# A change to a kernel

A Trainium2 kernel in raw Bass. Each change is traced through the code before it is run; then its result is given, and at the end why.

## The inputs

From the reference program:

~~~python
kernel_name = 'mk_xattn_seq_d1_seqx_r2_3ba68d'
~~~

The reference program's inputs, by name, type and shape:

~~~text
x: float32 [2, 2048, 512]
ctx_1024: float32 [2, 154, 512]
mask_BxS2_ik0: int32 [2, 154]
L0_xattn_ln0_w: float32 [512]
L0_xattn_ln0_b: float32 [512]
L0_xattn_qkv_w: float32 [1536, 512]
L0_xattn_sa_proj_w: float32 [512, 512]
L0_xattn_ln1_w: float32 [512]
L0_xattn_ln1_b: float32 [512]
L0_xattn_q_w: float32 [512, 512]
L0_xattn_k_w: float32 [512, 512]
L0_xattn_v_w: float32 [512, 512]
L0_xattn_ca_proj_w: float32 [512, 512]
L0_xattn_ln2_w: float32 [512]
L0_xattn_ln2_b: float32 [512]
L0_xattn_fc1_w: float32 [2048, 512]
L0_xattn_fc1_b: float32 [2048]
L0_xattn_fc2_w: float32 [512, 2048]
L0_xattn_fc2_b: float32 [512]
~~~

## The kernel

This version passes the check below. Parts that the changes do not touch are left out, as marked.

~~~python
import math
from contextlib import ExitStack
import concourse.bass as bass
from concourse import mybir
P = 128
ALU = mybir.AluOpType
ACT = mybir.ActivationFunctionType
F32 = mybir.dt.float32
F32R = mybir.dt.float32r
I32 = mybir.dt.int32
AX_X = mybir.AxisListType.X
HEAD_DIM = 32
HEADS_PER_GROUP = P // HEAD_DIM
TOK = 512
SUB = TOK // P
# ... lines 16 to 24 left out
    def sbuf(self, name, shape, dtype=F32):
        return self.stack.enter_context(self.nc.sbuf_tensor(f"{self.phase}_{name}", shape, dtype))
    def psum(self, name, shape):
        return self.stack.enter_context(self.nc.psum_tensor(f"{self.phase}_{name}", shape, F32))
    def sem(self, name):
        self.sems.append(self.nc.alloc_semaphore(f"{self.phase}_{name}"))
        return self.sems[-1]
# ... lines 32 to 435 left out
    second = first = 0
# ... lines 437 to 489 left out
def attention_phase(nc, name, q_t, k_t, v, out, keys, tiles_per_stage, mask_rows=None):
# ... lines 491 to 496 left out
    stages_per_group = tokens // batches // span
    groups = batches * groups_per_batch
    stages = groups * stages_per_group
    heads = HEADS_PER_GROUP
    scale = 1.0 / math.sqrt(HEAD_DIM)
    masked = mask_rows is not None
    base = 3 * HEAD_DIM
    score_rows = base + (2 if masked else 0)
    exp_rows = score_rows + 2
    long = keys >= TOK
    n_k = -(-keys // P)
# ... lines 508 to 518 left out
    ring = 3 if long else 2
    n_items = len(items)
    per_head = n_items // heads
# ... lines 522 to 524 left out
    p_slots = 8 if long else 4
# ... lines 526 to 530 left out
    n_sums = len(sum_ends)
# ... lines 532 to 546 left out
        at = 2 * sum_ends[p][1] + sum_lag
# ... lines 548 to 556 left out
    at = schedule.index(("first", n_parts - 1, 1))
# ... lines 558 to 564 left out
        at, (what, n, of) = schedule.index(after), job
# ... lines 566 to 573 left out
        last_sum = [job for job in schedule if job[0] == "add_up" and job[1] == (r + 1) * sums_per_tile - 1][0]
        of = last_sum[2]
# ... lines 576 to 589 left out
        what, number, of = job
# ... lines 591 to 600 left out
            if what == "second" and number == heads * (steps - n_k + tiles[-1]) + heads - 1:
                traffic.append((n, "k", j, of))
            if what == "weigh" and number == steps - n_k + tiles[-1]:
# ... lines 604 to 606 left out
    with ExitStack() as stack:
        m = Memory(nc, stack, name)
        k_move = m.sbuf("k_move", [P, heads, keys], F32R)
        k_hold = m.sbuf("k_hold", [P, heads, keys], F32R)
        q_hold = m.sbuf("q_hold", [P, heads, span], F32R)
        q_move = m.sbuf("q_move", [P, 2, heads, span], F32R)
        v_sb = m.sbuf("v_sb", [P, n_k, P])
        expo = m.sbuf("expo", [P, p_slots, heads, TOK])
        pair_sum = m.sbuf("pair_sum", [P, pair_slots, heads, TOK])
# ... lines 616 to 619 left out
        max_high = m.sbuf("max_high", [n_max, P], F32R)
        max_low = m.sbuf("max_low", [n_max, P], F32R)
# ... lines 622 to 625 left out
        first = m.psum("first", [P, ring, TOK])
        second = m.psum("second", [P, ring, TOK])
# ... lines 628 to 632 left out
        k_move_loaded = [m.sem(f"k_move_loaded{h}") for h in range(len(head_sets))]
        k_hold_loaded = [m.sem(f"k_hold_loaded{j}") for j in range(len(sets))]
        v_loaded = [m.sem(f"v_loaded{j}") for j in range(len(sets))]
        q_hold_loaded = [m.sem(f"q_hold_loaded{h}") for h in range(len(head_sets))]
        q_move_loaded = m.sem("q_move_loaded")
        max_loaded = m.sem("max_loaded")
        first_done = m.sem("first_done")
        first_read = m.sem("first_read")
# ... lines 641 to 643 left out
        second_done = m.sem("second_done")
# ... lines 645 to 647 left out
        total_done = m.sem("total_done")
# ... lines 649 to 651 left out
        mean_done = m.sem("mean_done")
        out_stored = [m.sem(f"out_stored{u}") for u in range(2)]
        waits_passed = m.sem("waits_passed")
        def ge(eng, sem, value, alone=False):
            if isinstance(value, int) and value <= 0:
                return
            if alone and not isinstance(value, int):
                wait_alone(eng, sem, value, waits_passed)
            else:
                eng.wait_ge(sem, value)
        k_count = 16 * (3 + masked)
        n_constants = 2 + masked
        with nc.Block() as block:
            @block.sync
            def _(sp):
                def stacked(dst, src, parts, rows, cols, sem):
                    for j, part in enumerate(parts):
                        sp.dma_start(dst[j * HEAD_DIM:(j + 1) * HEAD_DIM].bitcast(F32),
                                     src[part, rows, cols].rearrange("(a d) t -> d a t", d=HEAD_DIM)).then_inc(sem, 16)
                def group_of(g):
                    return g // groups_per_batch, g % groups_per_batch
                def mask_of(b, n_heads, k0, n):
                    return mask_rows[b, :, k0:k0 + n].unsqueeze(1).to_broadcast([2, n_heads, n])
                def load_k_move(g, h):
                    b, group = group_of(g)
                    a, n = head_sets[h][0], len(head_sets[h])
                    stacked(k_move[:, a:a + n], k_t, (0, 0, 1), bass.ds(group * P + a * HEAD_DIM, n * HEAD_DIM),
                            bass.ds(b * keys, keys), k_move_loaded[h])
                    if masked:
                        sp.dma_start(k_move[base:base + 2, a:a + n].bitcast(F32), mask_of(b, n, 0, keys)).then_inc(
                            k_move_loaded[h], 16)
                def load_k_hold(g, j):
                    b, group = group_of(g)
                    k0, n = sets[j][0] * width, len(sets[j]) * width
                    stacked(k_hold[:, :, k0:k0 + n], k_t, (0, 0, 1), bass.ds(group * P, P),
                            bass.ds(b * keys + k0, n), k_hold_loaded[j])
                    if masked:
                        sp.dma_start(k_hold[base:base + 2, :, k0:k0 + n].bitcast(F32), mask_of(b, heads, k0, n)).then_inc(
                            k_hold_loaded[j], 16)
# ... lines 691 to 696 left out
                def query_slice(i, r=0, n=span):
                    b, group = group_of(i // stages_per_group)
                    return group, bass.ds(b * (tokens // batches) + (i % stages_per_group) * span + r * TOK, n)
                def load_q_hold(i, h):
                    group, cols = query_slice(i)
                    a, n = head_sets[h][0], len(head_sets[h])
                    stacked(q_hold[:, a:a + n], q_t, (0, 1, 0), bass.ds(group * P + a * HEAD_DIM, n * HEAD_DIM), cols,
                            q_hold_loaded[h])
                def load_q_move(i):
                    group, cols = query_slice(i)
                    stacked(q_move[:, i % 2], q_t, (0, 1, 0), bass.ds(group * P, P), cols, q_move_loaded)
                def load_max(i):
                    ge(sp, first_read, n_reads * (i + 1), alone=True)
                    for row, src in ((score_rows, max_high), (score_rows + 1, max_low)):
                        sp.dma_start(q_move[row:row + 1, i % 2].rearrange("o a (s t) -> o (a s) t", t=P).bitcast(F32),
                                     src[:].bitcast(F32)).then_inc(max_loaded, 16)
                def store_out(i, r):
                    n = i * r_tiles + r
                    ge(sp, mean_done, n + 1, alone=True)
                    group, cols = query_slice(i, r, TOK)
                    sp.dma_start(out[bass.ds(group * P, P), cols], mean[:, r % n_acc]).then_inc(out_stored[r % n_acc], 16)
                def stage(i, g, qt):
# ... lines 719 to 721 left out
                    new_next = (qt + 1) % stages_per_group == 0 and not last
                    new_after = (qt + 2) % stages_per_group == 0 and not last2
                    after = (i + 2) // stages_per_group if isinstance(i, int) or stages_per_group == 1 else g + 1
# ... lines 725 to 754 left out
                for h in range(len(head_sets)):
# ... lines 756 to 758 left out
                    sp.wait_ge(first_done, per_head * (head_sets[h][-1] + 1))
# ... lines 760 to 775 left out
                for u in range(n_acc):
                    sp.wait_ge(out_stored[u], 16 * stages * r_tiles // n_acc)
            @block.gpsimd
            def _(pool):
                make_identity(nc, pool, identity, ident_done)
                pool.wait_ge(ident_done, 2)
                nc.gpsimd.memset(k_hold[base:base + 4].bitcast(F32), -1.0).then_inc(second_constants, 1)
                for u in range(2):
                    pool.wait_ge(second_constants, u + 1)
                    nc.gpsimd.memset(q_move[base:base + 4, u].bitcast(F32), 1.0).then_inc(second_constants, 1)
                pool.wait_ge(second_constants, 3)
                def add_pairs(i):
                    for n, (what, p) in enumerate(pool_ops):
                        if what == "pair":
# ... lines 790 to 794 left out
                            nc.gpsimd.tensor_tensor(pair_sum[0:width, p % pair_slots], expo[0:width, t % p_slots],
                                                    expo[0:width, (t + 1) % p_slots], ALU.add).then_inc(pool_done, 1)
                        else:
                            a, b = sum_ends[p]
                            ge(pool, pool_done, len(pool_ops) * i + n)
                            nc.gpsimd.tensor_tensor(pair_sum[0:width, a % pair_slots], pair_sum[0:width, a % pair_slots],
                                                    pair_sum[0:width, b % pair_slots], ALU.add).then_inc(pool_done, 1)
# ... lines 802 to 805 left out
            def _(pe):
                def first_pass(i, part):
                    n, half = part // parts, part % parts
                    a, s, k0 = items[n]
# ... lines 810 to 824 left out
                    if half == parts - 1:
                        mm.then_inc(first_done, 1)
                def turn_max(i):
                    ge(pe, row_max_done, i + 1)
                    nc.tensor.transpose(first[0:n_turned, 0, 0:P], row_max[:], identity[:]).then_inc(turned, 1)
                def second_pass(i, n):
                    t, a = n // heads, n % heads
                    r, k = t // n_k, t % n_k
                    if a == 0 and r == 0:
                        for j, tiles in enumerate(sets):
                            if k == tiles[0]:
                                ge(pe, k_hold_loaded[j], k_count * (i // stages_per_group + 1))
                    if n == 0:
                        ge(pe, q_move_loaded, 48 * (i + 1))
                        ge(pe, max_loaded, 32 * (i + 1))
                    held = n - ring if n >= ring else (heads * steps - 1 - n) // ring * ring + n - heads * steps
                    ge(pe, exp_done, heads * steps * i + held + 1)
                    nc.tensor.matmul(second[0:width, n % ring], k_hold[0:exp_rows, a, k * width:(k + 1) * width],
                                     q_move[0:exp_rows, i % 2, a, r * TOK:(r + 1) * TOK],
                                     start=True, stop=True).then_inc(second_done, 1)
                def weigh(i, t):
                    r, k = t // n_k, t % n_k
                    if r == 0:
                        for j, tiles in enumerate(sets):
                            if k == tiles[0]:
                                ge(pe, v_loaded[j], 16 * (i // stages_per_group + 1))
                    if k == 0:
                        ge(pe, weighted_read, i * r_tiles + r - n_acc + 1)
                    ge(pe, exp_done, heads * (steps * i + t) + heads)
                    for a in range(heads):
                        cols = slice(a * HEAD_DIM, (a + 1) * HEAD_DIM)
                        mm = nc.tensor.matmul(weighted[cols, r % n_acc], v_sb[0:width, k, cols],
                                              expo[0:width, t % p_slots, a], start=k == 0, stop=k == n_k - 1)
                    mm.then_inc(weighted_done, 1)
                def add_up(i, p):
                    r, k = p // sums_per_tile, p % sums_per_tile
                    a, b = sum_ends[p]
                    op = pool_ops.index(("sum", p) if b > a else ("pair", a))
                    slot = a % pair_slots
                    if k == 0:
                        ge(pe, sums_read, i * r_tiles + r - n_acc + 1)
                    ge(pe, pool_done, len(pool_ops) * i + op + 1)
                    for a in range(heads):
                        cols = slice(a * HEAD_DIM, (a + 1) * HEAD_DIM)
                        mm = nc.tensor.matmul(total[cols, r % n_acc], ones[0:width], pair_sum[0:width, slot, a],
                                              start=k == 0, stop=k == sums_per_tile - 1)
                    mm.then_inc(total_done, 1)
# ... lines 872 to 938 left out
            def _(dve):
                if masked:
                    nc.vector.memset(q_hold[base:base + 2].bitcast(F32), 1.0).then_inc(first_constants, 1)
# ... lines 942 to 944 left out
                def maxima(i, n):
                    a, s, k0 = items[n]
                    ge(dve, first_done, n_items * i + n + 1)
                    if long:
# ... lines 949 to 951 left out
                        nc.vector.tensor_reduce(part_max[:, a * r_tiles * SUB + s, k:k + 1], first[:, n % ring],
                                                AX_X, ALU.max).then_inc(first_read, 1)
                    else:
                        if n == 0:
                            ge(dve, turned, i)
                        at = a * r_tiles * SUB + s
                        nc.vector.tensor_reduce(
                            row_max[:, at:at + 2], first[:, n % ring, 0:2 * keys].rearrange("p (s k) -> p s k", k=keys),
                            AX_X, ALU.max).then_inc(first_read if n < n_items - 1 else row_max_done, 1)
                def split_max(i):
# ... lines 962 to 967 left out
                    nc.vector.tensor_copy(max_high[:], first[0:n_max, 0, 0:P]).then_inc(max_high_done, 1)
                    ge(dve, max_high_done, i + 1)
                    nc.vector.tensor_tensor(max_low[:], first[0:n_max, 0, 0:P], max_high[:].bitcast(F32),
                                            ALU.subtract).then_inc(first_read, 1 if long else 2)
                def divide(i, r, part):
                    n = i * r_tiles + r
                    if part < 2:
                        ge(dve, sums_read, n + 1)
                        ge(dve, mean_done, n)
                        cols = slice(part * (TOK // 2), (part + 1) * (TOK // 2))
                        nc.vector.reciprocal(inverse[:, cols], sums[:, cols]).then_inc(inverse_done, 1)
                    else:
# ... lines 980 to 983 left out
                        nc.vector.tensor_tensor(mean[:, u], unscaled[:], inverse[:], ALU.mult).then_inc(mean_done, 1)
# ... lines 985 to 1005 left out
                stage(stages - 1, True, False)
                for what, n, _ in tail:
                    if what == "divide":
                        for part in range(3):
                            divide(stages - 1, n, part)
def self_phase(nc, name, q_t, k_t, v, out, batches):
    tokens, features = q_t.shape[2], q_t.shape[1]
    keys = tokens // batches
    heads = HEADS_PER_GROUP
    groups_per_batch = features // P
    stages_per_group = keys // TOK
    groups = batches * groups_per_batch
    stages = groups * stages_per_group
    scale = 1.0 / math.sqrt(HEAD_DIM)
    base = 3 * HEAD_DIM
    exp_rows = base + 2
    n_k = keys // P
    n_items = heads * SUB * (keys // TOK)
    per_head = n_items // heads
    n_max = heads * SUB
    n_reads = n_items + 1
    n_seconds = heads * n_k
    blocks = n_k
    per_block = heads
    firsts_per_block = n_items // blocks
    ahead = per_head
    turn_after = 2
    ring = 3
# ... lines 1034 to 1043 stand in the diff
    def reads_until(i, n):
        if n < turn_after:
            return n_reads * i + n + (1 if isinstance(i, int) and i == 0 else 0)
        return n_reads * i + n + 1
    def reads_until_turned(i):
        if isinstance(i, int) and i == stages - 1:
            return n_reads * (i + 1)
        return n_reads * (i + 1) + turn_after
    def slot_free(i, slot, before):
        earlier = [n for n in range(before) if in_ring[n] == slot]
        turn = slot == turn_slot and before > turn_after
        if not earlier or (turn and earlier[-1] < turn_after):
            if turn:
                return reads_until_turned(i - 1) if not (isinstance(i, int) and i == 0) else 0
            if isinstance(i, int) and i == 0:
                return 0
            return reads_until(i - 1, [n for n in range(n_items) if in_ring[n] == slot][-1])
        return reads_until(i, earlier[-1])
    first_of = [[] for _ in range(blocks)]
    for n in range(n_items):
        at = n + ahead
# ... lines 1065 to 1074 stand in the diff
        half_sum = m.sbuf("half_sum", [P, 2, heads, TOK])
        ones = m.sbuf("ones", [P, HEAD_DIM])
        identity = m.sbuf("identity", [P, P])
        part_max = m.sbuf("part_max", [P, n_max, keys // TOK])
        row_max = m.sbuf("row_max", [P, n_max])
        max_high = m.sbuf("max_high", [n_max, P], F32R)
        max_low = m.sbuf("max_low", [n_max, P], F32R)
        unscaled = m.sbuf("unscaled", [P, TOK])
        mean = m.sbuf("mean", [P, TOK])
        first = m.psum("first", [P, ring, TOK])
        second = m.psum("second", [P, ring, TOK])
        weighted = m.psum("weighted", [P, TOK])
        total = m.psum("total", [P, TOK])
# ... lines 1088 to 1098 stand in the diff
        row_max_done = m.sem("row_max_done")
        turned = m.sem("turned")
        max_high_done = m.sem("max_high_done")
        second_done = m.sem("second_done")
        exp_done = m.sem("exp_done")
        pair_done = m.sem("pair_done")
        half_added = [m.sem(f"half_added{u}") for u in range(2)]
        weighted_done = m.sem("weighted_done")
        total_done = m.sem("total_done")
        weighted_read = m.sem("weighted_read")
        inverse_done = m.sem("inverse_done")
        mean_done = m.sem("mean_done")
        out_stored = m.sem("out_stored")
        waits_passed = m.sem("waits_passed")
        def ge(eng, sem, value, alone=False):
            if isinstance(value, int) and value <= 0:
                return
            if alone and not isinstance(value, int):
                wait_alone(eng, sem, value, waits_passed)
            else:
                eng.wait_ge(sem, value)
        with nc.Block() as block:
            @block.sync
            def _(sp):
                def stacked(dst, src, parts, rows, cols, sem):
                    for j, part in enumerate(parts):
                        sp.dma_start(dst[j * HEAD_DIM:(j + 1) * HEAD_DIM].bitcast(F32),
# ... lines 1126 to 1292 stand in the diff
                    for a in range(heads):
                        cols = slice(a * HEAD_DIM, (a + 1) * HEAD_DIM)
                        mm = nc.tensor.matmul(weighted[cols], v_sb[:, t, cols], expo[:, t % p_slots, a],
                                              start=t == 0, stop=t == n_k - 1)
                    mm.then_inc(weighted_done, 1)
# ... lines 1298 to 1344 stand in the diff
                    t, a = n // heads, n % heads
# ... lines 1346 to 1367 stand in the diff
                nc.vector.memset(ones[:], 1.0).then_inc(ones_done, 1)
                def maxima(i, n):
                    a, s, k0 = items[n]
                    ge(dve, first_done, n_items * i + n + 1)
                    if n == 0:
                        ge(dve, row_max_done, i)
                    k = k0 // TOK
                    nc.vector.tensor_reduce(part_max[:, a * SUB + s, k:k + 1], first[:, in_ring[n]], AX_X,
                                            ALU.max).then_inc(first_read, 1)
                    if n == n_items - 1:
                        ge(dve, first_read, reads_until(i, n))
                        ge(dve, turned, i)
                        nc.vector.tensor_reduce(row_max[:], part_max[:], AX_X, ALU.max).then_inc(row_max_done, 1)
                def split_max(i):
                    ge(dve, max_loaded, 32 * i)
                    ge(dve, turned, i + 1)
                    nc.vector.tensor_copy(max_high[:], first[0:n_max, turn_slot, 0:P]).then_inc(max_high_done, 1)
                    ge(dve, max_high_done, i + 1)
                    nc.vector.tensor_tensor(max_low[:], first[0:n_max, turn_slot, 0:P], max_high[:].bitcast(F32),
                                            ALU.subtract).then_inc(first_read, 1)
                def invert(i, part):
                    if part == 0:
                        ge(dve, total_done, n_sums * (i + 1))
                    cols = slice(part * (TOK // pieces), (part + 1) * (TOK // pieces))
                    nc.vector.reciprocal(total[:, cols], total[:, cols]).then_inc(inverse_done, 1)
                def divide(i):
                    ge(dve, inverse_done, pieces * (i + 1))
                    ge(dve, weighted_read, i + 1)
                    ge(dve, out_stored, 16 * i)
                    nc.vector.tensor_tensor(mean[:], total[:], unscaled[:], ALU.mult).then_inc(mean_done, 1)
                def period(i, with_last, with_next, with_after):
                    for j in range(blocks):
                        for at in range(per_block):
                            of, n = first_of[j][at]
                            if with_next if of == 1 else with_after:
# ... lines 1403 to 1411 stand in the diff
                for n in range(turn_after):
                    maxima(1, n)
                split_max(0)
                for n in range(turn_after, ahead):
                    maxima(1, n)
                period(0, False, True, True)
                with dve.Fori(1, stages - 2) as i:
                    period(i, True, True, True)
                period(stages - 2, True, True, False)
                period(stages - 1, True, False, False)
                for part in range(pieces):
                    invert(stages - 1, part)
                divide(stages - 1)
def context_phase(nc, ctx_t, mask, k_w, v_w, k_t, v, mask_rows):
    dim, keys = ctx_t.shape
    batches, batch_keys = mask.shape
    chunks = dim // P
    pieces = next(n for n in range(-(-keys // P), keys) if keys % n == 0)
    piece = keys // pieces
    assert keys <= TOK
    with ExitStack() as stack:
# ... lines 1433 to 1436 left out
        c_raw = m.sbuf("c_raw", [P, chunks, keys])
        c_high = m.sbuf("c_high", [P, chunks, keys], F32R)
        c_low = m.sbuf("c_low", [P, chunks, keys], F32R)
# ... lines 1440 to 1457 left out
        with nc.Block() as block:
            @block.sync
            def _(sp):
# ... lines 1461 to 1465 left out
                for part, src in ((0, bias_high), (1, bias_low)):
                    sp.dma_start(mask_rows[:, part], src[:].bitcast(F32)).then_inc(stored, 16)
                for g in range(chunks):
                    sp.wait_ge(result_ready, g + 1)
                    for part, src in ((0, k_high), (1, k_low)):
                        sp.dma_start(k_t[part, g * P:(g + 1) * P, :], src[:, g].bitcast(F32)).then_inc(stored, 16)
# ... lines 1472 to 1474 left out
                sp.wait_ge(stored, 16 * (2 + 2 * chunks + pieces))
            @block.scalar
            def _(act):
# ... lines 1478 to 1482 left out
                for g in range(chunks):
                    act.wait_ge(product_done, g + 1)
                    nc.scalar.activation(k_high[:, g], result[:, g, 0:keys], ACT.Copy).then_inc(k_high_done, 1)
            @block.vector
            def _(dve):
# ... lines 1488 to 1494 left out
                nc.vector.tensor_scalar(bias[:], mask_raw[:], -1.0, 1.0, ALU.mult, ALU.add).then_inc(bias_done, 1)
# ... lines 1496 to 1510 left out
            def _(pe):
                pe.wait_ge(split_done, 2)
                for g in range(chunks):
                    for c in range(chunks):
                        cols = slice(g * P, (g + 1) * P)
# ... lines 1516 to 1519 left out
                for n in range(pieces):
                    for c in range(chunks):
                        cols = slice(n * piece, (n + 1) * piece)
# ... lines 1523 to 1525 left out
def mlp_phase(nc, x_in, xn, w1, b1, w2, b2, out):
# ... lines 1527 to 1533 left out
    ring = 4
    slots = 2
    with ExitStack() as stack:
# ... lines 1537 to 1578 left out
        with nc.Block() as block:
            @block.sync
            def _(sp):
                x_view = x_in.rearrange("(t s p) d -> t p s d", p=P, s=SUB)
                out_view = out.rearrange("(t s p) d -> t p s d", p=P, s=SUB)
                def load_norm(t, u):
                    for part, to in ((0, xt_high), (1, xt_low)):
                        sp.dma_start(to[:, u].bitcast(F32), xn[part].rearrange("(c p) t -> p c t", p=P)[
                            :, :, bass.ds(t * TOK, TOK)]).then_inc(xn_loaded[u], 16)
                def load_x(t, u):
                    sp.dma_start(x[:, u], x_view[t]).then_inc(x_loaded[u], 16)
                def load_set(k):
# ... lines 1591 to 1593 left out
                    if k % 2 == 0:
                        src = w1.rearrange("(c p) n -> p c n", p=P)[:, :, j * per_set * P:(j + 1) * per_set * P]
                    else:
                        src = w2.rearrange("(k p) n -> p k n", p=P)[:, j * per_set:(j + 1) * per_set]
                    sp.dma_start(raw[:, k % 2], src).then_inc(w_loaded[k % 2], 16)
# ... lines 1599 to 1620 left out
            def _(pe):
                def first_product(t, u, j):
# ... lines 1623 to 1626 left out
                    if not (isinstance(t, int) and t == 0 and j < ring):
                        pe.wait_ge(gelu_done, steps * t + j - ring + 1)
                    cols = slice(j % per_set * P, (j % per_set + 1) * P)
# ... lines 1630 to 1634 left out
                def second_product(t, j):
# ... lines 1636 to 1638 left out
                    for s in range(SUB):
                        if j == 0 and not (isinstance(t, int) and t == 0):
                            pe.wait_ge(out_done, SUB * (t - 1) + s + 1)
                        cols = slice(s * P, (s + 1) * P)
# ... lines 1643 to 1657 left out
            def _(act):
# ... lines 1659 to 1664 left out
                def split_high(k):
                    act.wait_ge(w_loaded[k % 2], 16 * (k // 2 + 1))
                    to = w1_high if k % 2 == 0 else w2_high
                    nc.scalar.activation(to[:, k // 2], raw[:, k % 2], ACT.Copy).then_inc(w_high_done, 1)
# ... lines 1669 to 1678 left out
            def _(dve):
# ... lines 1680 to 1687 left out
                def add_bias(t, u):
                    dve.wait_ge(x_loaded[u], 16 * (t // 2 + 1))
                    for s in range(SUB):
                        nc.vector.tensor_tensor(x[:, u, s], x[:, u, s], b2_row[:], ALU.add).then_inc(bias_added, 1)
# ... lines 1692 to 1715 left out
def transformer_block(nc, x, ctx_t, mask, ln0_w, ln0_b, wq, wk, wv, sa_w, ln1_w, ln1_b, cq_w, ck_w, cv_w, ca_w,
# ... lines 1717 to 1721 left out
    q_t = scratch("q_t", [2, dim, tokens])
    k_t = scratch("k_t", [2, dim, tokens])
# ... lines 1724 to 1774 left out
~~~

## The check

Each version is built for the chip and then run in the instruction-level simulator with its race detector on. The run must end, and the outputs must be finite and agree with the reference within bounds. A version can fail by a data race, a semaphore race, a deadlock, NaN or inf, wrong values, a read of memory that it has not written, or a refusal by the build. The simulator fills memory that was never written with NaN and refuses most reads of bytes that still belong to an earlier tile.

## Change 1, to the kernel above

~~~diff
--- before.py
+++ after.py
@@ -1034,10 +1034,13 @@
     p_slots = 8
     pieces = 4
     k_set = n_k // 4
+    q_slots = 4
+    round_stages = 2 * stages_per_group
+    rounds = stages // round_stages
     n_pairs = n_k // 2
     n_sums = 2
-    adds_per_stage = n_pairs // 2 - 1
-    sums_after = {4: [(-1, 0), (-1, 1)]}
+    n_adds = n_pairs + 1
+    late_sum, early_sum, invert_from, max_sent = 4, 15, 5, 13
     items = [(a, s, k0) for a in range(heads) for s in range(SUB) for k0 in range(0, keys, TOK)]
     in_ring = [0, 1] + [(n + turn_after) % ring for n in range(turn_after, n_items)]
     turn_slot = turn_after % ring
@@ -1065,10 +1068,8 @@
         first_of[n // firsts_per_block].append((1, at) if at < n_items else (2, at - n_items))
     with ExitStack() as stack:
         m = Memory(nc, stack, name)
-        k_move = m.sbuf("k_move", [P, heads, keys], F32R)
-        k_hold = m.sbuf("k_hold", [P, heads, keys], F32R)
-        q_hold = m.sbuf("q_hold", [P, heads, TOK], F32R)
-        q_move = m.sbuf("q_move", [P, 2, heads, TOK], F32R)
+        k = m.sbuf("k", [P, 2, heads, keys], F32R)
+        q = m.sbuf("q", [P, q_slots, heads, TOK], F32R)
         v_sb = m.sbuf("v_sb", [P, n_k, P])
         expo = m.sbuf("expo", [P, p_slots, heads, TOK])
         pair_sum = m.sbuf("pair_sum", [P, 2, heads, TOK])
@@ -1088,11 +1089,10 @@
         ident_done = m.sem("ident_done")
         ones_done = m.sem("ones_done")
         rows_set = m.sem("rows_set")
-        k_move_loaded = [m.sem(f"k_move_loaded{a}") for a in range(heads)]
-        k_hold_loaded = [m.sem(f"k_hold_loaded{j}") for j in range(4)]
+        k_loaded = [m.sem(f"k_loaded{a}") for a in range(heads)]
         v_loaded = [m.sem(f"v_loaded{j}") for j in range(4)]
-        q_hold_loaded = [m.sem(f"q_hold_loaded{a}") for a in range(heads)]
-        q_move_loaded = m.sem("q_move_loaded")
+        q_first_loaded = [m.sem(f"q_first_loaded{a}") for a in range(heads)]
+        q_loaded = [m.sem(f"q_loaded{u}") for u in range(2)]
         max_loaded = m.sem("max_loaded")
         first_done = m.sem("first_done")
         first_read = m.sem("first_read")
@@ -1126,167 +1126,149 @@
                                      src[part, rows, cols].rearrange("(a d) t -> d a t", d=HEAD_DIM)).then_inc(sem, 16)
                 def group_of(g):
                     return g // groups_per_batch, g % groups_per_batch
-                def load_k_move(g, a):
+                def load_k(g, u, a):
                     b, group = group_of(g)
-                    stacked(k_move[:, a:a + 1], k_t, (0, 0, 1), bass.ds(group * P + a * HEAD_DIM, HEAD_DIM),
-                            bass.ds(b * keys, keys), k_move_loaded[a])
-                def load_k_hold(g, j):
-                    b, group = group_of(g)
-                    k0, n = j * k_set * P, k_set * P
-                    stacked(k_hold[:, :, k0:k0 + n], k_t, (0, 0, 1), bass.ds(group * P, P), bass.ds(b * keys + k0, n),
-                            k_hold_loaded[j])
+                    stacked(k[:, u, a:a + 1], k_t, (0, 0, 1), bass.ds(group * P + a * HEAD_DIM, HEAD_DIM),
+                            bass.ds(b * keys, keys), k_loaded[a])
                 def load_v(g, j):
                     b, group = group_of(g)
                     k0 = j * k_set
                     sp.dma_start(v_sb[:, k0:k0 + k_set],
                                  v[bass.ds(b * keys + k0 * P, k_set * P), bass.ds(group * P, P)]
                                  .rearrange("(k p) d -> p k d", p=P)).then_inc(v_loaded[j], 16)
-                def query_slice(i):
-                    b, group = group_of(i // stages_per_group)
-                    return group, bass.ds(b * keys + (i % stages_per_group) * TOK, TOK)
-                def load_q_hold(i, a):
-                    group, cols = query_slice(i)
-                    stacked(q_hold[:, a:a + 1], q_t, (0, 1, 0), bass.ds(group * P + a * HEAD_DIM, HEAD_DIM), cols,
-                            q_hold_loaded[a])
-                def load_q_move(i):
-                    group, cols = query_slice(i)
-                    stacked(q_move[:, i % 2], q_t, (0, 1, 0), bass.ds(group * P, P), cols, q_move_loaded)
-                def load_max(i):
-                    ge(sp, first_read, reads_until_turned(i), alone=True)
-                    for row, src in ((base, max_high), (base + 1, max_low)):
-                        sp.dma_start(q_move[row:row + 1, i % 2].rearrange("o a (s t) -> o (a s) t", t=P).bitcast(F32),
-                                     src[:].bitcast(F32)).then_inc(max_loaded, 16)
-                def store_out(i):
-                    ge(sp, mean_done, i + 1, alone=True)
-                    group, cols = query_slice(i)
+                def query_slice(r, c):
+                    b, group = group_of(2 * r + c // stages_per_group)
+                    return group, bass.ds(b * keys + c % stages_per_group * TOK, TOK)
+                def load_q(r, c):
+                    group, cols = query_slice(r, c)
+                    stacked(q[:, c % q_slots], q_t, (0, 1, 0), bass.ds(group * P, P), cols, q_loaded[c % 2])
+                def load_first_q(a):
+                    stacked(q[:, 0, a:a + 1], q_t, (0, 1, 0), bass.ds(a * HEAD_DIM, HEAD_DIM), bass.ds(0, TOK),
+                            q_first_loaded[a])
+                def store_out(r, c):
+                    ge(sp, mean_done, round_stages * r + c + 1, alone=True)
+                    group, cols = query_slice(r, c)
                     sp.dma_start(out[bass.ds(group * P, P), cols], mean[:]).then_inc(out_stored, 16)
-                def period(i, g, qt):
+                def period(r, c):
+                    i = round_stages * r + c
                     number = i if isinstance(i, int) else None
-                    has_next = number is None or number < stages - 1
-                    has_after = number is None or number < stages - 2
-                    new_next = (qt + 1) % stages_per_group == 0 and has_next
-                    new_after = (qt + 2) % stages_per_group == 0 and has_after
-                    after = (i + 2) // stages_per_group if number is not None else g + 1
-                    def heads_free(a):
-                        if has_after:
-                            ge(sp, first_done, n_items * (i + 1) + per_head * (a + 1), alone=True)
-                            load_q_hold(i + 2, a)
-                            if new_after:
-                                load_k_move(after, a)
-                    def k_free(j):
-                        if new_next:
-                            ge(sp, second_done, n_seconds * i + heads * k_set * (j + 1), alone=True)
-                            load_k_hold(g + 1, j)
+                    g, qt = 2 * r + c // stages_per_group, c % stages_per_group
+                    last_group = number is not None and number >= stages - stages_per_group
                     def v_free(j):
-                        if new_next:
+                        if qt == stages_per_group - 1 and not last_group:
                             ge(sp, weighted_done, n_k * i + k_set * (j + 1), alone=True)
                             load_v(g + 1, j)
-                    if has_next:
+                    if number is None or number < stages - 3:
                         ge(sp, second_done, n_seconds * i, alone=True)
-                        ge(sp, q_move_loaded, 48 * (i + 1), alone=True)
-                        load_q_move(i + 1)
-                    heads_free(0)
+                        ge(sp, q_loaded[(c + 1) % 2], 48 * (round_stages // 2 * r + (c + 2) // 2), alone=True)
+                        load_q(r, c + 3)
+                    if qt == 0 and not last_group:
+                        for a in range(heads):
+                            load_k(g + 1, (c // stages_per_group + 1) % 2, a)
                     if qt == 0 and number != 0:
                         ge(sp, weighted_done, n_k * i, alone=True)
                         load_v(g, 3)
-                    k_free(0)
-                    heads_free(1)
                     v_free(0)
                     if number != 0:
-                        store_out(i - 1)
-                    k_free(1)
-                    heads_free(2)
+                        store_out(r, c - 1)
                     v_free(1)
-                    k_free(2)
-                    heads_free(3)
-                    if has_next:
-                        load_max(i + 1)
                     v_free(2)
-                    k_free(3)
                 for a in range(heads):
-                    load_q_hold(0, a)
-                    load_k_move(0, a)
-                load_q_move(0)
-                sp.wait_ge(rows_set, 1)
+                    load_first_q(a)
+                    load_k(0, 0, a)
+                load_q(0, 1)
+                load_q(0, 2)
                 for j in range(4):
-                    load_k_hold(0, j)
                     load_v(0, j)
-                for a in range(heads):
-                    sp.wait_ge(first_done, per_head * (a + 1))
-                    load_q_hold(1, a)
-                sp.wait_ge(rows_set, 3)
-                load_max(0)
-                for qt in range(stages_per_group):
-                    period(qt, 0, qt)
-                with sp.Fori(1, groups - 1) as g:
-                    for qt in range(stages_per_group):
-                        period(g * stages_per_group + qt, g, qt)
-                for qt in range(stages_per_group):
-                    period((groups - 1) * stages_per_group + qt, groups - 1, qt)
-                store_out(stages - 1)
+                period(0, 0)
+                with sp.Fori(0, rounds - 1) as r:
+                    for c in range(1, round_stages + 1):
+                        period(r, c)
+                for c in range(1, round_stages):
+                    period(rounds - 1, c)
+                store_out(rounds - 1, round_stages - 1)
                 sp.wait_ge(out_stored, 16 * stages)
             @block.gpsimd
             def _(pool):
                 make_identity(nc, pool, identity, ident_done)
                 pool.wait_ge(ident_done, 2)
-                nc.gpsimd.memset(k_hold[base:base + 2].bitcast(F32), -1.0).then_inc(rows_set, 1)
                 for u in range(2):
-                    pool.wait_ge(rows_set, u + 1)
-                    nc.gpsimd.memset(q_move[base:base + 2, u].bitcast(F32), 0.0).then_inc(rows_set, 1)
-                pool.wait_ge(rows_set, 3)
-                def add_pair(i, p):
-                    u, t = p % 2, 2 * p
+                    ge(pool, rows_set, u)
+                    nc.gpsimd.memset(k[base:base + 2, u].bitcast(F32), -1.0).then_inc(rows_set, 1)
+                pool.wait_ge(rows_set, 2)
+                def add_pair(i, p, to):
+                    t = 2 * p
                     ge(pool, exp_done, n_seconds * i + heads * (t + 2))
-                    if 2 <= p < 4:
-                        ge(pool, total_done, n_sums * i)
-                        to = half_sum[:, u]
-                    else:
-                        ge(pool, half_added[u], 16 * (adds_per_stage * i + max(p // 2 - 1, 0)))
-                        to = pair_sum[:, u]
                     nc.gpsimd.tensor_tensor(to, expo[:, t % p_slots], expo[:, (t + 1) % p_slots], ALU.add).then_inc(
                         pair_done, 1)
-                def add_half(i, p):
-                    u = p % 2
-                    ge(pool, pair_done, n_pairs * i + p + 1)
+                def add_half(i, p, u, part):
+                    ge(pool, pair_done, n_adds * i + p + 1, alone=True)
                     pool.dma_start(half_sum[:, u].rearrange("p a t -> p (a t)"),
-                                   pair_sum[:, u].rearrange("p a t -> p (a t)"), accum_op=ALU.add).then_inc(
+                                   pair_sum[:, part].rearrange("p a t -> p (a t)"), accum_op=ALU.add).then_inc(
                         half_added[u], 16)
                 def add_pairs(i):
-                    for p in range(n_pairs):
-                        add_pair(i, p)
-                        if p >= 2:
-                            add_half(i, p)
+                    ge(pool, total_done, n_sums * i - 1)
+                    add_pair(i, 0, half_sum[:, 0])
+                    ge(pool, total_done, n_sums * i)
+                    add_pair(i, 1, half_sum[:, 1])
+                    ge(pool, half_added[1], 48 * i)
+                    add_pair(i, 2, pair_sum[:, 0])
+                    add_half(i, 2, 0, 0)
+                    ge(pool, pair_done, n_adds * i)
+                    add_pair(i, 3, pair_sum[:, 1])
+                    add_half(i, 3, 1, 1)
+                    ge(pool, half_added[0], 32 * i + 16)
+                    add_pair(i, 4, pair_sum[:, 0])
+                    add_half(i, 4, 0, 0)
+                    ge(pool, half_added[1], 48 * i + 16)
+                    add_pair(i, 5, pair_sum[:, 1])
+                    add_half(i, 5, 1, 1)
+                    ge(pool, half_added[0], 32 * i + 32)
+                    add_pair(i, 6, pair_sum[:, 0])
+                    ge(pool, half_added[1], 48 * i + 32, alone=True)
+                    add_half(i, 6, 1, 0)
+                    add_pair(i, 7, pair_sum[:, 1])
+                    ge(pool, half_added[1], 48 * i + 48)
+                    ge(pool, pair_done, n_adds * i + n_pairs)
+                    nc.gpsimd.tensor_tensor(half_sum[:, 1], half_sum[:, 1], pair_sum[:, 1], ALU.add).then_inc(
+                        pair_done, 1)
                 add_pairs(0)
                 with pool.Fori(1, stages) as i:
                     add_pairs(i)
             @block.tensor
             def _(pe):
-                def first_pass(i, n):
+                def first_pass(r, c, n):
+                    i = round_stages * r + c
                     a, s, k0 = items[n]
                     if n % per_head == 0:
-                        ge(pe, q_hold_loaded[a], 48 * (i + 1))
-                        ge(pe, k_move_loaded[a], 48 * (i // stages_per_group + 1))
+                        if isinstance(i, int) and i == 0:
+                            pe.wait_ge(q_first_loaded[a], 48)
+                        elif a == 0:
+                            ge(pe, q_loaded[c % 2], 48 * (round_stages // 2 * r + (c + 1) // 2))
+                        if c % stages_per_group == 0:
+                            ge(pe, k_loaded[a], 48 * (2 * r + c // stages_per_group + 1))
                     ge(pe, first_read, slot_free(i, in_ring[n], n))
-                    nc.tensor.matmul(first[:, in_ring[n]], q_hold[0:base, a, s * P:(s + 1) * P],
-                                     k_move[0:base, a, k0:k0 + TOK], start=True, stop=True).then_inc(first_done, 1)
+                    nc.tensor.matmul(first[:, in_ring[n]], q[0:base, c % q_slots, a, s * P:(s + 1) * P],
+                                     k[0:base, c // stages_per_group % 2, a, k0:k0 + TOK],
+                                     start=True, stop=True).then_inc(first_done, 1)
                 def turn_max(i):
                     ge(pe, first_read, slot_free(i + 1, turn_slot, turn_after))
                     ge(pe, row_max_done, i + 1)
                     nc.tensor.transpose(first[0:n_max, turn_slot, 0:P], row_max[:], identity[:]).then_inc(turned, 1)
-                def second_pass(i, n):
+                def second_pass(r, c, n):
+                    i = round_stages * r + c
                     t, a = n // heads, n % heads
-                    if a == 0 and t % k_set == 0:
-                        ge(pe, k_hold_loaded[t // k_set], 48 * (i // stages_per_group + 1))
                     if n == 0:
-                        ge(pe, q_move_loaded, 48 * (i + 1))
                         ge(pe, max_loaded, 32 * (i + 1))
                     held = n - ring if n >= ring else (n_seconds - 1 - n) // ring * ring + n - n_seconds
                     ge(pe, exp_done, n_seconds * i + held + 1)
-                    nc.tensor.matmul(second[:, n % ring], k_hold[0:exp_rows, a, t * P:(t + 1) * P],
-                                     q_move[0:exp_rows, i % 2, a], start=True, stop=True).then_inc(second_done, 1)
-                def weigh(i, t):
-                    if t % k_set == 0:
-                        ge(pe, v_loaded[t // k_set], 16 * (i // stages_per_group + 1))
+                    nc.tensor.matmul(second[:, n % ring],
+                                     k[0:exp_rows, c // stages_per_group % 2, a, t * P:(t + 1) * P],
+                                     q[0:exp_rows, c % q_slots, a], start=True, stop=True).then_inc(second_done, 1)
+                def weigh(r, c, t):
+                    i = round_stages * r + c
+                    if t % k_set == 0 and c % stages_per_group == 0:
+                        ge(pe, v_loaded[t // k_set], 16 * (2 * r + c // stages_per_group + 1))
                     if t == 0:
                         ge(pe, weighted_read, i)
                     ge(pe, exp_done, n_seconds * i + heads * (t + 1))
@@ -1298,47 +1280,53 @@
                 def add_up(i, n):
                     if n == 0:
                         ge(pe, mean_done, i)
-                    ge(pe, half_added[n], 16 * adds_per_stage * (i + 1))
+                        ge(pe, half_added[0], 32 * (i + 1))
+                    else:
+                        ge(pe, pair_done, n_adds * (i + 1))
                     for a in range(heads):
                         cols = slice(a * HEAD_DIM, (a + 1) * HEAD_DIM)
                         mm = nc.tensor.matmul(total[cols], ones[:], half_sum[:, n, a],
                                               start=n == 0, stop=n == n_sums - 1)
                     mm.then_inc(total_done, 1)
-                def batch(i, j, with_last, with_this):
-                    if j > 0 and with_this:
-                        weigh(i, j - 1)
-                    if j == 0 and with_last:
-                        weigh(i - 1, n_k - 1)
-                    for of, n in sums_after.get(j, ()):
-                        if with_this if of == 0 else with_last:
-                            add_up(i + of, n)
-                def period(i, with_last, with_next, with_after):
+                tiles_of = n_k // blocks
+                def batch(r, c, j, with_last, with_this):
+                    for t in range(tiles_of * (j - 1), tiles_of * j):
+                        if t >= 0 and with_this:
+                            weigh(r, c, t)
+                        if t < 0 and with_last:
+                            weigh(r, c - 1, t + n_k)
+                    if j == late_sum and with_last:
+                        add_up(round_stages * r + c - 1, 1)
+                    if j == early_sum and with_this:
+                        add_up(round_stages * r + c, 0)
+                def period(r, c, with_last, with_next, with_after):
                     for j in range(blocks):
                         for at in range(per_block):
                             of, n = first_of[j][at]
                             if with_next if of == 1 else with_after:
-                                first_pass(i + of, n)
+                                first_pass(r, c + of, n)
                             if of == 2 and n == turn_after - 1 and with_next:
-                                turn_max(i + 1)
-                            second_pass(i, j * per_block + at)
-                        batch(i, j, with_last, True)
+                                turn_max(round_stages * r + c + 1)
+                            second_pass(r, c, j * per_block + at)
+                        batch(r, c, j, with_last, True)
                 pe.wait_ge(ident_done, 2)
                 pe.wait_ge(ones_done, 1)
                 for n in range(n_items):
-                    first_pass(0, n)
+                    first_pass(0, 0, n)
                 for n in range(turn_after):
-                    first_pass(1, n)
+                    first_pass(0, 1, n)
                 turn_max(0)
                 for n in range(turn_after, ahead):
-                    first_pass(1, n)
-                pe.wait_ge(rows_set, 3)
-                period(0, False, True, True)
-                with pe.Fori(1, stages - 2) as i:
-                    period(i, True, True, True)
-                period(stages - 2, True, True, False)
-                period(stages - 1, True, False, False)
-                for j in range(5):
-                    batch(stages, j, True, False)
+                    first_pass(0, 1, n)
+                pe.wait_ge(rows_set, 2)
+                period(0, 0, False, True, True)
+                with pe.Fori(0, rounds - 1) as r:
+                    for c in range(1, round_stages + 1):
+                        period(r, c, True, True, True)
+                for c in range(1, round_stages):
+                    period(rounds - 1, c, True, c < round_stages - 1, c < round_stages - 2)
+                for j in range(late_sum + 1):
+                    batch(rounds - 1, round_stages, j, True, False)
             @block.scalar
             def _(act):
                 def exponential(i, n):
@@ -1346,22 +1334,35 @@
                     if a == 0:
                         ge(act, weighted_done, n_k * i + t - p_slots + 1)
                         if t % 2 == 0:
-                            ge(act, pair_done, n_pairs * i + (t - p_slots) // 2 + 1)
+                            p = (t - p_slots) // 2
+                            ge(act, pair_done, n_adds * i + p + 1 if p >= 0 else n_adds * (i - 1) + p + n_pairs + 1)
                     ge(act, second_done, n_seconds * i + n + 1)
                     nc.scalar.activation(expo[:, t % p_slots, a], second[:, n % ring], ACT.Exp, scale=scale).then_inc(
                         exp_done, 1)
+                def load_max(r, c):
+                    ge(act, first_read, reads_until_turned(round_stages * r + c), alone=True)
+                    for row, src in ((base, max_high), (base + 1, max_low)):
+                        act.dma_start(q[row:row + 1, c % q_slots].rearrange("o a (s t) -> o (a s) t", t=P).bitcast(F32),
+                                      src[:].bitcast(F32)).then_inc(max_loaded, 16)
                 def take_weighted(i):
                     ge(act, weighted_done, n_k * (i + 1))
                     ge(act, mean_done, i)
                     nc.scalar.activation(unscaled[:], weighted[:], ACT.Copy).then_inc(weighted_read, 1)
-                def period(i, with_last):
+                def period(r, c, with_last, with_next):
+                    i = round_stages * r + c
                     for n in range(n_seconds):
                         exponential(i, n)
                         if n == per_block + 1 and with_last:
                             take_weighted(i - 1)
-                period(0, False)
-                with act.Fori(1, stages) as i:
-                    period(i, True)
+                        if n == (max_sent + 1) * per_block - 1 and with_next:
+                            load_max(r, c + 1)
+                load_max(0, 0)
+                period(0, 0, False, True)
+                with act.Fori(0, rounds - 1) as r:
+                    for c in range(1, round_stages + 1):
+                        period(r, c, True, True)
+                for c in range(1, round_stages):
+                    period(rounds - 1, c, True, c < round_stages - 1)
                 take_weighted(stages - 1)
             @block.vector
             def _(dve):
@@ -1403,9 +1404,9 @@
                                 maxima(i + of, n)
                             if of == 2 and n == turn_after - 1 and with_next:
                                 split_max(i + 1)
-                            if with_last and 5 <= j < 5 + pieces and at == 1:
-                                invert(i - 1, j - 5)
-                            if with_last and j == 5 + pieces and at == 1:
+                            if with_last and invert_from <= j < invert_from + pieces and at == 1:
+                                invert(i - 1, j - invert_from)
+                            if with_last and j == invert_from + pieces and at == 1:
                                 divide(i - 1)
                 for n in range(n_items):
                     maxima(0, n)
~~~

### Trace

1. Inventory, in diff order.
 - Constants: `q_slots`, `round_stages`, `rounds`, `n_adds`, block numbers; `sums_after` goes.
 - SBUF: `k` with 2 group slots and `q` with 4 stage slots replace `k_move`, `k_hold`, `q_hold`, `q_move`.
 - Semaphores: `k_loaded[a]`, `q_first_loaded[a]`, `q_loaded[2]`.
 - SP: new load order, unrolled by rounds; `load_max` leaves SP.
 - Pool: memsets of `k` rows; pairs 0 and 1 go straight to `half_sum`, and a ninth add appears.
 - PE: indices by (r, c); `total` summed in two places, blocks 15 and 4.
 - ACT: new `pair_done` count; `load_max` as ACT DMAs.
 - DVE: named block numbers only.

2. Sizes. `n_pairs` in the new Pool code runs 0 to 7, so n_k = 16, keys = 2048, stages_per_group = 4, round_stages = 8, n_items = 64, ahead = 16. SBUF per partition: k 65536, q 32768, v 8192, expo 65536, pair_sum 16384, half_sum 16384, unscaled and mean 4096, ones 128, identity 512, part_max 256, row_max 64, max_high and max_low 1024. The sum is 210880 B against about 208 KiB (the Trainium skill's SBUF page). It fits with about 1,900 B.

3. Constant rows. `nc.gpsimd.memset(k[base:base + 2, u]...)` writes partitions 96 and 97 of both slots, and PE waits `rows_set` 2 before the first second pass. K loads touch partitions 0 to 95 only. The removed memset of `q_move` rows: is q row 96 or 97 read unwritten? `load_max` writes 4·512 = 2048 elements from 16·128, the whole row, and PE waits `max_loaded` 32(i+1). Closed.

4. q slots. Period c loads c+3 into slot (c+3)%4, last used by c−1; `ge(sp, second_done, n_seconds * i)` covers that stage's second passes, and its first passes are earlier on PE. Counts: c=1 needs `q_loaded[1]` 48, c=2 needs `q_loaded[0]` 48, c=3 needs 96, c=10 needs 48·5 (loads 2, 4, 6, 8, 10). Before each load SP waits for the earlier load on that semaphore: at c=0, `q_loaded[1]` ≥ 48, then load 3; at c=1, `q_loaded[0]` ≥ 48, then load 4. At the end, i < stages−3 permits c ≤ 4, loading up to 7. Consistent.

5. Pool. Pair 0 waits `total_done` 2i−1, after `add_up(i-1, 0)` read `half_sum[:,0]`; pair 1 waits 2i. DMA of p=2 waits `pair_done` 9i+3. Pair 4 reuses `pair_sum[0]` after `half_added[0]` 32i+16; pair 5 after `half_added[1]` 48i+16; pair 6 after 32i+32; its DMA waits 48i+32, so accumulates on half 1 do not overlap. The ninth add waits 48i+48 and 9i+8. Next stage: pair 2 waits 48i (the p=6 DMA), pair 3 waits 9i (the ninth add). Each reuse has its wait.

6. PE sums and ACT. `add_up(i,0)` at block 15 waits `mean_done` i and 32(i+1); `add_up(i,1)` at block 4 of the next period waits 9(i+1). DVE inverts only after `total_done` 2(i+1), so the open accumulation in `total` is not touched. ACT at t=0 of stage i waits 9(i−1)+5: pairs 0 to 4 of the earlier stage, and pair 4 read tiles 8 and 9 in slots 0 and 1. At t=8 it waits 9i+1. Correct.

7. Could ACT's `load_max` hang? It follows exponential 55 and needs the split of stage i+1 and reads 0 and 1 of stage i+2. PE issues these at block 12, around second pass 49, which needs only exponential 46. DVE's `split_max(i+1)` needs `max_loaded` 32(i+1), from the previous `load_max`. For stage 0: 64+2+1 = 67 = 65+2. No cycle. SP's `store_out` and `v_free` waits are all on work that PE and DVE reach independently.

8. Rounds. Loop stages are 8r+1 to 8r+8 for r up to rounds−2, then the tail's 7 stages; with the initial stage 0, every stage occurs once. `tiles_of` = 1; the final batches 0 to 4 do weigh tile 15 and the late sum. Closed.

9. V. `load_v(g+1, j)` follows `weighted_done` of the last stage's tiles of set j, and set 3 is loaded at qt=0 after all 16. PE waits once per group for each set. Closed.

10. k slots in steady state. At qt=0 of group g, `load_k(g + 1, ...)` overwrites the slot of g−1, behind `second_done` 64i. PE has passed its `k_loaded` wait for group g by then: a=0 at block 12 of period i−2, a=1 to 3 in period i−1. Memory and count both hold.

11. k at the start. SP issues `load_k(0, 0, a)`, three DMAs of 16 on `k_loaded[a]`, then q and v loads, then `period(0, 0)`. There i=0, so `ge(sp, second_done, 0)` returns without a wait. The only remaining wait is `q_loaded[1]` ≥ 48. Then qt=0 issues `load_k(1, 1, a)`, three more DMAs on the same `k_loaded[a]`. PE's wait for stage 0 is `k_loaded[a]` ≥ 48. Does anything hold group 1's increments until group 0's 48 have arrived or PE has passed? No wait on `k_loaded` or `first_done` stands in SP's path. The old code sent the next `load_k_move` only behind `first_done`.

12. Does the `q_loaded[1]` wait stand in, since that load was issued after group 0's k? The Trainium skill's DMA page says completion is not FIFO per issuing engine and that two in-flight DMAs sharing a semaphore can fill each other's count. It also says an increment lands after earlier writes of the same SDMA engine; with 32-partition transfers on 16 engines that may order them on the chip. By semaphores alone it is not ordered: two DMAs of group 0 and one of group 1 make 48. The code keeps an explicit `q_loaded` wait for precisely this situation with q; k has none.

13. Weighing. Slots, counts, space and accumulation hold; the one open place is group 1's k load sharing `k_loaded[a]` with group 0's at stage 0. The forecast is a semaphore race there, with some doubt because the q wait may be credited with order.

Verdict before the run: it fails with a semaphore race (chance of passing: 36 in 100).

### Result

The version passed the check. It also gave the right result on a Trainium2 chip.

## Why change 1 passed

A near version failed with a semaphore race:

~~~text
SemaphoreRace: PE (I-3381) waits for semaphore $115 self_q_loaded >= 48, which can be met by SP (I-2544) (incremented it to 16), SP (I-2545) (incremented it to 32), SP (I-2546) (incremented it to 48) and also by SP (I-2544) (incremented it to 16), SP (I-2545) (incremented it to 32), SP (I-2546) (incremented it to 48), SP (I-2547) (incremented it to 64), SP (I-2548) (incremented it to 80), SP (I-2549) (incremented it to 96), SP (I-2557) (incremented it to 144): on hardware the wait may pass after either.
~~~

From that version to this one:

~~~diff
--- before.py
+++ after.py
@@ -1093,5 +1093,5 @@
         v_loaded = [m.sem(f"v_loaded{j}") for j in range(4)]
         q_first_loaded = [m.sem(f"q_first_loaded{a}") for a in range(heads)]
-        q_loaded = m.sem("q_loaded")
+        q_loaded = [m.sem(f"q_loaded{u}") for u in range(2)]
         max_loaded = m.sem("max_loaded")
         first_done = m.sem("first_done")
@@ -1142,5 +1142,5 @@
                 def load_q(r, c):
                     group, cols = query_slice(r, c)
-                    stacked(q[:, c % q_slots], q_t, (0, 1, 0), bass.ds(group * P, P), cols, q_loaded)
+                    stacked(q[:, c % q_slots], q_t, (0, 1, 0), bass.ds(group * P, P), cols, q_loaded[c % 2])
                 def load_first_q(a):
                     stacked(q[:, 0, a:a + 1], q_t, (0, 1, 0), bass.ds(a * HEAD_DIM, HEAD_DIM), bass.ds(0, TOK),
@@ -1161,5 +1161,5 @@
                     if number is None or number < stages - 3:
                         ge(sp, second_done, n_seconds * i, alone=True)
-                        ge(sp, q_loaded, 48 * (i + 2), alone=True)
+                        ge(sp, q_loaded[(c + 1) % 2], 48 * (round_stages // 2 * r + (c + 2) // 2), alone=True)
                         load_q(r, c + 3)
                     if qt == 0 and not last_group:
@@ -1245,5 +1245,5 @@
                             pe.wait_ge(q_first_loaded[a], 48)
                         elif a == 0:
-                            ge(pe, q_loaded, 48 * i)
+                            ge(pe, q_loaded[c % 2], 48 * (round_stages // 2 * r + (c + 1) // 2))
                         if c % stages_per_group == 0:
                             ge(pe, k_loaded[a], 48 * (2 * r + c // stages_per_group + 1))
~~~

The easiest place to break is the wait for stage 1's query tile, the first load on `q_loaded`. SP issues `load_q(0, 1)` and `load_q(0, 2)` with no wait between them. With one `q_loaded`, PE's `>= 48` for stage 1 could fill from both loads: the message lists I-2544 to I-2546 (to 48) against a set that adds I-2547 to I-2549 (to 96) and I-2557 (to 144).

Now `q_loaded[c % 2]` puts stage 1 on `q_loaded[1]` and stage 2 on `q_loaded[0]`. Before a semaphore's next load SP waits for its full count: period 0 waits `q_loaded[1]` 48 before load 3, and period 2 waits 96 before load 5. PE's 48 and 96 then have one source each. The rule is in the DMA page (two DMAs in flight sharing a semaphore can fill each other's count) and in the message.

`k_loaded[a]` has two loads near the start as well, but that same 48 wait stands between them. The k loads of group 0 were issued before `load_q(0, 1)` on the same queue, and both have 32 partitions, so 16 engines each. By the page, each engine's increment is strongly ordered after its earlier writes. A full 48 therefore implies that the k increments have landed. That the checker credits this is likely, inferred from the pass.

The trace in hindsight. Steps 12 and 13 went wrong. The facts in step 11 are true, but its question has the answer yes: the `q_loaded[1]` wait that it names holds group 1's increments back. Step 13's forecast of a race on `k_loaded[a]` rests on step 12 and falls with it. Step 12 says "By semaphores alone it is not ordered: two DMAs of group 0 and one of group 1 make 48." It assumed that a wait on another semaphore orders nothing, right after stating the rule that does: a strongly ordered increment lands after every earlier write of its engine. The code shows `load_k(0, 0, a)` ahead of `load_q(0, 1)`, and `ge(sp, q_loaded[(c + 1) % 2], ...)` ahead of `load_k(g + 1, ...)`. With a slowest dim of 32 on each side, all 16 engines take part in each load, so the wait covers the k increments.

Step 12 also says k has no wait for this situation; the q wait serves it. The "not FIFO" warning it cites concerns DMAs with different engine counts.

Step 4 counted the q waits correctly, yet did not say why two semaphores are needed. The sum in step 2 recounts to 210880 B, and the counts in steps 5 to 8 agree.

To carry over. When prefetch loads are moved forward on one queue and a wait names less than the total of the loads sharing its semaphore, check that those loads are separated by a full-count wait, or that the later load is ordered after the consumer's wait. A wait on a later DMA of that queue can serve when both spread over the same 16 engines.
